# A change to a kernel

A Trainium2 kernel in Tile for eight cores. Each change is traced through the code before it is run; then its result is given, and at the end why.

## The inputs

From the reference program:

~~~python
kernel_name = 'mk_adaln_d1_jaxref_r4_58890e'
_drawn_inputs = setup_float32
def setup_float32(seed: int=0):
    np.random.seed(seed)
    _w = jnp.asarray
    def _L0_attn_setup():
        import jax, jax.numpy as jnp
        import numpy as np
        B, T, EMB, HEADS = (4, 512, 256, 16)
        CHUNK = EMB // HEADS
        key = jax.random.key(0)
        kx, kq, kk, kv, ku = jax.random.split(key, 5)
        s = CHUNK ** (-0.5)
        return {'x': jax.random.normal(kx, (B, T, EMB), jnp.float32), 'Wq': jax.random.normal(kq, (CHUNK, CHUNK), jnp.float32) * s, 'Wk': jax.random.normal(kk, (CHUNK, CHUNK), jnp.float32) * s, 'Wv': jax.random.normal(kv, (CHUNK, CHUNK), jnp.float32) * s, 'Wu': jax.random.normal(ku, (EMB, EMB), jnp.float32) * EMB ** (-0.5), 'bu': jnp.zeros((EMB,), jnp.float32)}
    _L0_attn_in = _L0_attn_setup()
    def _L0_ffn_setup():
        import jax, jax.numpy as jnp
        import numpy as np
        E = 16
        K = 4
        NG = 4
        TG = 2
        SCALE = 2.5
        NORM_TOPK = True
        H = 256
        I = 128
        SH_I = I * 2
        B, S = (2, 512)
        key = jax.random.key(0)
        ks = jax.random.split(key, 9)
        def w(k, shape, fan_in):
            return jax.random.normal(k, shape, jnp.float32) * (1.0 / np.sqrt(fan_in))
        return {'hidden_states': jax.random.normal(ks[0], (B, S, H), jnp.float32), 'gate_w': w(ks[1], (E, H), H), 'gate_bias': jnp.zeros((E,), jnp.float32), 'Wg': w(ks[2], (E, I, H), H), 'Wu': w(ks[3], (E, I, H), H), 'Wd': w(ks[4], (E, H, I), I), 'Ws_g': w(ks[5], (SH_I, H), H), 'Ws_u': w(ks[6], (SH_I, H), H), 'Ws_d': w(ks[7], (H, SH_I), SH_I)}
    _L0_ffn_in = _L0_ffn_setup()
    _L0_c = _w((lambda *s: np.random.randn(*s).astype(np.float32) * 0.05)(1, 256))
    _L0_wmod = _w((lambda *s: np.random.randn(*s).astype(np.float32) * 0.05)(256, 6 * 256) * 256 ** (-0.5))
    _d = {'L0_attn_x': _L0_attn_in['x'], 'L0_attn_Wq': _L0_attn_in['Wq'], 'L0_attn_Wk': _L0_attn_in['Wk'], 'L0_attn_Wv': _L0_attn_in['Wv'], 'L0_attn_Wu': _L0_attn_in['Wu'], 'L0_attn_bu': _L0_attn_in['bu'], 'L0_ffn_gate_w': _L0_ffn_in['gate_w'], 'L0_ffn_gate_bias': _L0_ffn_in['gate_bias'], 'L0_ffn_Wg': _L0_ffn_in['Wg'], 'L0_ffn_Wu': _L0_ffn_in['Wu'], 'L0_ffn_Wd': _L0_ffn_in['Wd'], 'L0_ffn_Ws_g': _L0_ffn_in['Ws_g'], 'L0_ffn_Ws_u': _L0_ffn_in['Ws_u'], 'L0_ffn_Ws_d': _L0_ffn_in['Ws_d'], 'L0_c': _L0_c, 'L0_wmod': _L0_wmod}
    _x0 = _d['L0_attn_x']
    _d['L0_attn_x'] = jax.random.normal(jax.random.fold_in(jax.random.key(0), 1), (1, 4096, 256), dtype=_x0.dtype)
    del _x0
    return _d
def setup_float32(seed=0):
    import zlib
    import numpy as np
    out = dict(_drawn_inputs(seed))
    spreads = {'L0_attn_bu': (0.0, 0.1), 'L0_ffn_gate_bias': (0.0, 0.1)}
    factors = {}
    for name, (base, spread) in spreads.items():
        noise = np.random.default_rng([zlib.crc32(name.encode()), seed]).standard_normal(out[name].shape)
        drawn = base * np.exp(spread * noise) if base else spread * noise
        out[name] = jnp.asarray(drawn.astype(out[name].dtype))
    for name, factor in factors.items():
        out[name] = (out[name] * factor).astype(out[name].dtype)
    return out
def setup_inputs():
    return {k: jnp.asarray(v).astype(jnp.bfloat16) for k, v in setup_float32(0).items()}
~~~

## The kernel

This version passes the check below. Parts that the changes do not touch are left out, as marked.

~~~python
from contextlib import ExitStack
import numpy as np
import ml_dtypes
from concourse import mybir, bass
from concourse.libnrt import (
    PhysicalAddress,
    get_dma_mask_from_physical,
    logical_to_physical_core_id,
)
ACT = mybir.ActivationFunctionType
ALU = mybir.AluOpType
AX = mybir.AxisListType
F32 = mybir.dt.float32
BF = mybir.dt.bfloat16
I32 = mybir.dt.int32
PE = mybir.EngineType.PE
POOL = mybir.EngineType.Pool
T, D, H, C = 4096, 256, 16, 16
NB = 32
NQ = 512
E = 16
I = 128
Q_SAFE = 1.05
def input_shard_spec():
    return {}
def _consts():
    ident = np.eye(128, dtype=np.float32)
# ... lines 28 to 40 left out
def _natmask():
    m = np.zeros((8, 128, 1024), np.float32)
    p = np.arange(128)[:, None]
    j = np.arange(1024)[None, :]
    for r in range(8):
        m[r] = j <= 8 * p + r
    return m.astype(ml_dtypes.bfloat16)
def _masks():
    m = np.zeros((8, 128, 16), np.float32)
    p = np.arange(128)[:, None]
    q = np.arange(16)[None, :]
    for r in range(8):
        m[r] = (p <= 8 * q + r).astype(np.float32)
    return m.astype(ml_dtypes.bfloat16)
def kernel(tc, ins, outs):
    nc = tc.nc
    V, S, G, P, SP = nc.vector, nc.scalar, nc.gpsimd, nc.tensor, nc.sync
# ... lines 58 to 60 left out
    mk_d = nc.inline_tensor(_masks(), name="cmask")
    nm_d = nc.inline_tensor(_natmask(), name="cnat")
    def bc(ap, shape):
        return ap.to_broadcast(shape)
    with (
        tc.sbuf_pool(name="cst", bufs=1) as cst,
        tc.sbuf_pool(name="wk", bufs=2) as wk,
        tc.sbuf_pool(name="wst", bufs=24) as wst,
        tc.sbuf_pool(name="ppa", bufs=3) as ppa,
        tc.sbuf_pool(name="ppb", bufs=2) as ppb,
        tc.sbuf_pool(name="wks", bufs=3) as wks,
        tc.sbuf_pool(name="w1", bufs=1) as w1,
        tc.sbuf_pool(name="qpool", bufs=8) as qpool,
        tc.sbuf_pool(name="hpool", bufs=1) as hpool,
        tc.sbuf_pool(name="natp", bufs=1) as natp,
    ):
        ALL = {PE, POOL, mybir.EngineType.Activation, mybir.EngineType.DVE, mybir.EngineType.SP}
        def tile_a():
            return psa.tile([128, 4, 512], F32, name="scA")
        def tile_b():
            return psb.tile([128, 3, 512], F32, name="scB")
        def tile_v():
            return psv.tile([128, 512], F32, name="pv")
# ... lines 84 to 86 left out
        where = {}
        for pi, pc in enumerate(pieces):
            for j, b in enumerate(pc):
                where[b] = (pi, j)
        region = ExitStack()
        region.enter_context(tc.manual_schedule(engines=ALL))
        if True:
            xp = {}
            xall = cst.tile([128, 32, D], BF, name="XR")
            def load_piece(pi):
                pc = pieces[pi]
                if pi == 0:
                    SP.dma_start(out=xall[:, 0, :], in_=x[0, 0:128, :])
                    pc = pc[1:]
                SP.dma_start(
                    out=xall[:, pc[0] : pc[-1] + 1, :],
                    in_=x[0, pc[0] * 128 : (pc[-1] + 1) * 128, :].rearrange("(b p) d -> p b d", p=128),
                )
                xp[pi] = [xall[:, b, :] for b in pieces[pi]]
            load_piece(0)
            crow = cst.tile([1, 256], BF, name="crow")
            S.dma_start(out=crow[:], in_=ins["L0_c"][:, :])
            wmod = cst.tile([128, 2, 1536], BF, name="wmod")
            wm = ins["L0_wmod"].rearrange("(k p) n -> p k n", p=128)
            S.dma_start(out=wmod[:, :, 0:512], in_=wm[:, :, 0:512])
            wqkv = cst.tile([16, 3, 16], BF, name="wqkv")
            for i, n in enumerate(["L0_attn_Wq", "L0_attn_Wk", "L0_attn_Wv"]):
                G.dma_start(out=wqkv[:, i, :], in_=ins[n][:, :])
            gbias = cst.tile([1, 16], BF, name="gbias")
            G.dma_start(out=gbias[:], in_=ins["L0_ffn_gate_bias"][None, :])
            cw = cst.tile([128, 512 + 2048], BF, name="cw")
# ... lines 118 to 124 left out
            xq = cst.tile([128, 4, D], BF, name="xq")
# ... lines 126 to 134 left out
            mask = cst.tile([128, 16], BF, name="mask")
# ... lines 136 to 138 left out
            VP, KT = {}, {}
            for pi, pc in enumerate(pieces):
                VP[pi] = cst.tile([128, len(pc), 16, 32], BF, name=f"V{pi}")
                if pi < 5:
                    if pi == 0:
                        ka = cst.tile([128, 8192], BF, name="KA")
# ... lines 145 to 147 left out
                else:
                    KT[pi] = cst.tile([128, len(pc), 4, 128], BF, name=f"K{pi}")[:]
            def fill_v(eng, pi):
                v32 = VP[pi][:].rearrange("p b h c -> p (b h c)").bitcast(I32).rearrange("p (b c) -> p b c", c=16)
                eng.memset(v32[:, :, 8:9], 16256)
                eng.memset(v32[:, :, 9:16], 0)
            fill_v(V, 0)
            one11 = cst.tile([1, 128], BF, name="one11")
            V.memset(one11[:], 1.0)
            warm = cst.tile([1, 8], F32, name="warm")
            G.memset(warm[:], 0.0)
            S.activation(out=warm[:], in_=warm[:], func=ACT.Exp)
            wkr = cst.tile([16, 2, 8, 32], BF, name="wkr")
            G.memset(wkr[:], 0.0)
            ql = cst.tile([128, 2, 8, 32], BF, name="ql")
            G.memset(ql[:], 0.0)
            wqr = cst.tile([16, 8, 16], BF, name="wqr")
# ... lines 165 to 169 left out
            def ln_chain(st, n, want_nb=False):
                def nt():
                    return wst.tile([128, 8], F32, name="ln")[:, 0:n]
                R = {}
# ... lines 174 to 195 left out
                return fs, R
            def weave(main, fill, at):
                for i, f in enumerate(main):
                    f()
                    if i in at and fill:
                        fill.pop(0)()
                while fill:
                    fill.pop(0)()
            th = w1.tile([1, 256], F32, name="th")
            S.activation(out=th[:], in_=crow[:], func=ACT.Tanh, scale=0.5)
            sc_c = w1.tile([1, 256], F32, name="sc_c")
            scb = w1.tile([1, 256], BF, name="scb")
            st = wk.tile([128, 8, 6], F32, name="st_k")
# ... lines 209 to 218 left out
            ctp, amp, colp, mr0, mr1, mr2, misc, ztp = (pre.tile([128, 512], F32, name=f"pre{i}") for i in range(8))
# ... lines 220 to 222 left out
            cT = cst.tile([128, 2, 128], BF, name="cT")
# ... lines 224 to 229 left out
            modr = cst.tile([128, 1536], F32, name="modr")
            rvr = cst.tile([128, 256], F32, name="rvr")
            gbiasB = cst.tile([128, 16], F32, name="gbiasB")
            mcol = cst.tile([128, 8], F32, name="mcol")
# ... lines 234 to 249 left out
            bmA = cst.tile([128, 8, 16], BF, name="bmA")
# ... lines 251 to 259 left out
            zq = w1.tile([128, 4, D], BF, name="zq")
            def v_write(pi, j, r, mean):
                V.tensor_scalar(
                    out=VP[pi][:, j, :, 0:16], in0=xp[pi][j].rearrange("p (h c) -> p h c", h=16),
                    scalar1=mean, scalar2=r, op0=ALU.subtract, op1=ALU.mult)
            def k_dma(pi):
                SP.dma_start_transpose(
                    out=KT[pi].rearrange("p b g t -> p (b g) t"), in_=VP[pi][:].rearrange("p b h c -> p (b h c)"))
            zt = ztp[:].bitcast(BF)
            zqT = hpool.tile([128, 2, NQ], BF, name="hT")
            def zq_write(k):
                for t in range(4):
                    c = slice(k * 128, (k + 1) * 128)
                    V.tensor_scalar(out=zq[:, t, c], in0=xq[:, t, c], scalar1=mq[:, t : t + 1], scalar2=rq[:, t : t + 1], op0=ALU.subtract, op1=ALU.mult)
            def zq_tr(k, zt):
                for t in range(4):
                    P.transpose(zt[:, t * 128 : (t + 1) * 128], zq[:, t, k * 128 : (k + 1) * 128], ident)
# ... lines 277 to 288 left out
            zq_tr(0, zt)
            V.tensor_scalar(out=zqT[:, 0, :], in0=zt[:, 0:512], scalar1=mcol[:, 2:3], scalar2=mcol[:, 0:1], op0=ALU.mult, op1=ALU.add)
            Q = [qpool.tile([128, NQ], BF, name="Q") for _ in range(4)]
            def q_mm(g, dst):
                P.matmul(dst, lhsT=ql[:, g // 2].rearrange("p h c -> p (h c)")[:, (g % 2) * 128 : (g % 2) * 128 + 128], rhs=zqT[:, g // 2, :], start=True, stop=True)
            qp0 = pre.tile([128, 512], F32, name="pre0")
            q_mm(0, qp0[:])
            qp1 = pre.tile([128, 512], F32, name="pre1")
            q_mm(1, qp1[:])
            S.copy(out=Q[0][:], in_=qp0[:])
            S.copy(out=Q[1][:], in_=qp1[:])
            pre_es.close()
            att_es = ExitStack()
            psa = att_es.enter_context(tc.psum_pool(name="psa", bufs=1))
            psb = att_es.enter_context(tc.psum_pool(name="psb", bufs=1))
            psv = att_es.enter_context(tc.psum_pool(name="psv", bufs=1))
            ready = {0}
            def prep_lists(bi):
                cols = [(pi, j) for pi in batches[bi] for j in range(len(pieces[pi]))]
                n = len(cols)
                stt = wk.tile([128, 8, 6], F32, name="st_k")
                stats = [
                    (lambda c=c, pi=pi, j=j: V.bn_stats(out=stt[:, c, :], in_=xp[pi][j])) for c, (pi, j) in enumerate(cols)
                ]
                chain, R = ln_chain(stt[:, 0:n, :], n)
                writes = []
                for c, (pi, j) in enumerate(cols):
                    def f(c=c, pi=pi, j=j):
                        last = j == len(pieces[pi]) - 1
                        v_write(pi, j, R["r"][:, c : c + 1], R["mean"][:, c : c + 1])
                        if last:
                            k_dma(pi)
                            ready.add(pi)
                    writes.append(f)
                return stats, chain, writes
# ... lines 324 to 354 left out
            wu_T = cst.tile([128, 2, D], BF, name="wu_T")
            bu = cst.tile([1, D], BF, name="bu")
            wgT = cst.tile([128, 2, 18, I], BF, name="wgT")
            wuT = cst.tile([128, 2, 18, I], BF, name="wuT")
            wdT = cst.tile([128, 18, D], BF, name="wdT")
            gwT = cst.tile([128, 2, 16], BF, name="gwT")
            def late_loads():
                G.dma_start(out=bu[:], in_=ins["L0_attn_bu"][None, :])
                G.dma_start(out=cw[:, 512:2560], in_=cb_d[:, 512:2560])
            def weight_transposes():
                SP.dma_start_transpose(out=wu_T[:], in_=ins["L0_attn_Wu"][:, :])
                SP.dma_start_transpose(out=gwT[:], in_=ins["L0_ffn_gate_w"][:, :])
                for n, sn, dst in (("Wg", "Ws_g", wgT), ("Wu", "Ws_u", wuT)):
                    SP.dma_start_transpose(
                        out=dst[:, :, 0:16, :].rearrange("p k e i -> p k (e i)"),
                        in_=ins["L0_ffn_" + n].rearrange("e i h -> (e i) h"))
                    SP.dma_start_transpose(
                        out=dst[:, :, 16:18, :].rearrange("p k e i -> p k (e i)"), in_=ins["L0_ffn_" + sn][:, :])
                SP.dma_start_transpose(
                    out=wdT[:, 0:16, :].rearrange("p e d -> p (e d)").unsqueeze(1), in_=ins["L0_ffn_Wd"].rearrange("e h i -> (e h) i"))
                SP.dma_start_transpose(out=wdT[:, 16:18, :], in_=ins["L0_ffn_Ws_d"][:, :])
            gaB = cst.tile([128, D], F32, name="gaB")
            gbB = cst.tile([128, D], F32, name="gbB")
            gbI = cst.tile([128, 2, D], BF, name="gbI")
            wuv = cst.tile([128, 4, D], BF, name="wuv")
            vl = w1.tile([128, 2, 256], BF, name="vl")
            oh = w1.tile([1, 128], BF, name="oh")
            def clampg(dst, src):
                ab = w1.tile([128, D], F32, name="cg")
                sg_ = w1.tile([128, D], F32, name="cs")
                V.tensor_scalar(out=ab[:], in0=src, scalar1=-1.0, scalar2=None, op0=ALU.mult)
                V.tensor_tensor(out=ab[:], in0=src, in1=ab[:], op=ALU.max)
                V.tensor_scalar(out=sg_[:], in0=src, scalar1=0.0, scalar2=2.0, op0=ALU.is_ge, op1=ALU.mult)
                V.tensor_scalar(out=sg_[:], in0=sg_[:], scalar1=-1.0, scalar2=None, op0=ALU.add)
                V.scalar_tensor_tensor(out=dst[:], in0=ab[:], scalar=0.25, in1=sg_[:], op0=ALU.max, op1=ALU.mult)
            def mod_cols():
                V.tensor_scalar(out=mcol[:, 6:8], in0=mcol[:, 6:8], scalar1=1.0, scalar2=None, op0=ALU.add)
                ut = w1.tile([128, 2, 8, 16], F32, name="ut")
                uc = w1.tile([128, 2], F32, name="uc")
                rvm = w1.tile([128, 8, 16], F32, name="rvm")
# ... lines 395 to 411 left out
            def fold_wuv(gs):
                pm = tile_b()
                for i, g in enumerate(gs):
                    P.matmul(pm[:, i, 0:256], lhsT=vl[:, g // 2, (g % 2) * 128 : (g % 2) * 128 + 128], rhs=wu_T[:, g // 2, :], start=True, stop=(g != 0))
                    if g == 0:
                        P.matmul(pm[:, i, 0:256], lhsT=oh[:], rhs=bu[:], start=False, stop=True)
                for i, g in enumerate(gs):
                    V.tensor_tensor(out=wuv[:, g, :], in0=pm[:, i, 0:256], in1=gaB[:], op=ALU.mult)
            tri = cst.tile([128, 2, 4, 4], F32, name="tri")
            gbh = cst.tile([128, 16], F32, name="gbh")
            def router_consts():
                V.tensor_scalar(out=gbh[:], in0=gbiasB[:], scalar1=0.5, scalar2=None, op0=ALU.add)
                V.memset(tri[:], 0.0)
                for j in range(4):
                    if j > 0:
                        V.memset(tri[:, 0, j, 0:j], 1.0)
                    if j < 3:
                        V.memset(tri[:, 1, j, j + 1 : 4], 1.0)
            qm = cst.tile([128, 8], F32, name="qm")
            flag = cst.tile([1, 1], I32, name="flag")
            flags = []
            def guard_max(g):
                V.tensor_reduce(out=qm[:, g : g + 1], in_=Q[g][:], axis=AX.X, op=ALU.max)
                V.tensor_reduce(out=qm[:, 4 + g : 5 + g], in_=Q[g][:], axis=AX.X, op=ALU.min)
            def guard_flag():
                qb = w1.tile([128, 8], BF, name="qb")
                V.tensor_scalar(out=qb[:, 0:4], in0=qm[:, 0:4], scalar1=Q_SAFE, scalar2=None, op0=ALU.is_gt)
                V.tensor_scalar(out=qb[:, 4:8], in0=qm[:, 4:8], scalar1=-Q_SAFE, scalar2=None, op0=ALU.is_lt)
                q1 = w1.tile([128, 1], F32, name="q1")
                V.tensor_reduce(out=q1[:], in_=qb[:], axis=AX.X, op=ALU.add)
                q2 = w1.tile([128, 1], BF, name="q2")
                V.tensor_copy(out=q2[:], in_=q1[:])
                pm = tile_b()
                P.matmul(pm[0:1, 0, 0:1], lhsT=q2[:], rhs=q2[:], start=True, stop=True)
                V.tensor_scalar(out=flag[:], in0=pm[0:1, 0, 0:1], scalar1=0.5, scalar2=None, op0=ALU.is_gt)
            def guard_load():
                flags.append(nc.values_load(
                    flag[0:1, 0:1], min_val=0, max_val=1,
                    skip_runtime_bounds_check_because="a comparison wrote 0 or 1, and only a branch reads it"))
            def gb_diag():
                router_consts()
                V.memset(gbI[:], 0.0)
                for k in range(2):
                    V.tensor_tensor(out=gbI[:, k, k * 128 : (k + 1) * 128], in0=ident, in1=gbB[:, k * 128 : (k + 1) * 128], op=ALU.mult)
            def fold_wd(j):
                V.tensor_tensor(
                    out=wdT[:, 2 * j : 2 * j + 2, :], in0=wdT[:, 2 * j : 2 * j + 2, :],
                    in1=bc(gbB[:].unsqueeze(1), [128, 2, D]), op=ALU.mult)
# ... lines 460 to 473 left out
            nch = len(gch)
            def emit_qk(ci):
                g, kind, ch = chunks[ci]
                sc = tile_a() if kind == "A" else tile_b()
                for u in range(2):
                    for j, (s, hh) in enumerate(ch):
                        if u >= len(s):
                            continue
                        off = sum(NQ - 16 * b for b in s[:u])
                        b = s[u]
                        nb_ = NQ - 16 * b
                        pi, jj = where[b]
                        P.matmul(
                            sc[:, j, off : off + nb_],
                            lhsT=KT[pi][32 * hh : 32 * hh + 17, jj, g, :],
                            rhs=Q[g][32 * hh : 32 * hh + 17, 16 * b : NQ],
                            start=True, stop=True, tile_position=(32 * hh, 0), skip_group_check=True,
                        )
                return sc
            def emit_exp(ci, sc, shifted=False):
                g, kind, ch = chunks[ci]
                n = len(ch)
                w = sum(NQ - 16 * b for b in ch[0][0])
                pt = ppa.tile([128, 4, 512], BF, name="ptA") if kind == "A" else ppb.tile([128, 3, 512], BF, name="ptB")
                S.activation(out=pt[:, 0:n, 0:w], in_=sc[:, 0:n, 0:w], func=ACT.Exp)
                def mul_mask(ap, n):
                    mk = bc(mask[:].unsqueeze(1), [128, n, 16])
                    if shifted:
                        V.scalar_tensor_tensor(out=ap, in0=ap, scalar=3e38, in1=mk, op0=ALU.min, op1=ALU.mult)
                    else:
                        G.tensor_tensor(out=ap, in0=ap, in1=mk, op=ALU.mult)
                mul_mask(pt[:, 0:n, 0:16], n)
                js = 0
                while js < n:
                    s = ch[js][0]
                    je = js
                    while je < n and ch[je][0] is s:
                        je += 1
                    if len(s) > 1:
                        o = NQ - 16 * s[0]
                        mul_mask(pt[:, js:je, o : o + 16], je - js)
                    js = je
                return pt
            def emit_pv(ci, pt, acc):
                g, kind, ch = chunks[ci]
                last = ci % nch == nch - 1
                for u in range(2):
                    for j, (s, hh) in enumerate(ch):
                        if u >= len(s):
                            continue
                        off = sum(NQ - 16 * b for b in s[:u])
                        b = s[u]
                        nb_ = NQ - 16 * b
                        pi, jj = where[b]
                        P.matmul(
                            acc[32 * hh : 32 * hh + 32, 16 * b : NQ],
                            lhsT=VP[pi][:, jj, 4 * g + hh, :],
                            rhs=pt[:, j, off : off + nb_],
                            start=(b == 0), stop=last, tile_position=(0, 32 * hh), skip_group_check=True,
                        )
            On = []
            def finish_group(acc, on=None):
                ot = wk.tile([128, 16, 32], F32, name="ot")
                V.transpose(ot[:].rearrange("p a b -> p (a b)"), acc[:])
                rl = wk.tile([128, 16, 1], F32, name="rl")
                V.reciprocal(out=rl[:], in_=ot[:, :, 16:17])
                om = wk.tile([128, 16, 32], BF, name="om")
                V.tensor_tensor(out=om[:], in0=ot[:], in1=bc(rl[:], [128, 16, 32]), op=ALU.mult)
                if on is None:
                    on = qpool.tile([128, NQ], BF, name="Q")
                    On.append(on)
                V.transpose(on[:], om[:].rearrange("p a b -> p (a b)"))
            NCH = len(chunks)
            side = {4: [late_loads], nch + 1: [lambda: clampg(gaB, modr[:, 512:768])], nch + 3: [mod_cols],
                    nch + 6: [lambda: fold_wuv([0])], nch + 8: [lambda: fold_wuv([1])],
                    nch + 10: [lambda: fold_wuv([2])], nch + 12: [lambda: fold_wuv([3])],
                    nch + 15: [lambda: clampg(gbB, modr[:, 1280:1536])], 2 * nch + 1: [gb_diag]}
            for j in range(9):
                side[2 * nch + 3 + 2 * j] = [lambda j=j: fold_wd(j)]
            def alloc_recv():
                rv_ = cst.tile([128, 32, D], BF, name="XR")
                recv.extend(rv_[:, 8 * t : 8 * t + 8, :] for t in range(4))
            def clear_recv(t):
                V.memset(recv[t].rearrange("p r d -> p (r d)").bitcast(F32), 0.0)
# ... lines 558 to 569 left out
            for ci in range(NCH):
# ... lines 571 to 580 left out
                while prepping:
# ... lines 582 to 585 left out
                    if next(prep, "end") == "end":
                        prepping = False
                        weight_transposes()
                for f in side.get(ci, []):
                    f()
                if ci == 1:
                    qp = tile_b()
                    zq_tr(1, qp[:, 0, :].bitcast(BF))
                elif ci == 2:
                    scs[3] = emit_qk(3)
                    scs[4] = emit_qk(4)
                elif ci + 2 < NCH:
                    scs[ci + 2] = emit_qk(ci + 2)
                emit_pv(ci, pt, acc)
                if ci % nch == nch - 1:
                    finish_group(acc)
            S.activation(out=warm[:], in_=warm[:], func=ACT.Silu)
            region.close()
        with tc.If(flags[0] > 0):
            nmask = cst.tile([128, 1536], F32, name="modr")[:, 0:1024]
            nmb = cst.tile([128, 2, 1536], BF, name="wmod")[:, 0, 0:1024]
            SP.dma_start(out=nmb, in_=nm_d[bass.ds(pid, 1)].rearrange("o p m -> (o p) m"))
            V.tensor_scalar(out=nmask, in0=nmb, scalar1=-1.0, scalar2=1e30, op0=ALU.add, op1=ALU.mult)
            for g in range(4):
                for t in range(4):
                    neg = natp.tile([128, 128], BF, name="neg")
                    V.memset(neg[:], 0.0)
                    for hh in range(4):
                        mx = natp.tile([128, 8], F32, name="mx")
                        for i in range(2 * t + 2):
                            sn = psv.tile([128, 512], F32, name="pv")
                            for c in range(4):
                                pi, jj = where[4 * i + c]
                                P.matmul(
                                    sn[:, 128 * c : 128 * c + 128],
                                    lhsT=Q[g][32 * hh : 32 * hh + 17, 128 * t : 128 * t + 128],
                                    rhs=KT[pi][32 * hh : 32 * hh + 17, jj, g, :],
                                    start=True, stop=True, tile_position=(32 * hh, 0), skip_group_check=True)
                            if i < 2 * t:
                                V.tensor_reduce(out=mx[:, i : i + 1], in_=sn[:], axis=AX.X, op=ALU.max)
                            else:
                                sm_ = wk.tile([128, 16, 32], F32, name="ot")[:].rearrange("p a b -> p (a b)")
                                j = i - 2 * t
                                V.tensor_tensor(out=sm_, in0=sn[:], in1=nmask[:, 512 * j : 512 * j + 512], op=ALU.add)
                                V.tensor_reduce(out=mx[:, i : i + 1], in_=sm_, axis=AX.X, op=ALU.max)
                        m1 = natp.tile([128, 1], F32, name="m1")
                        V.tensor_reduce(out=m1[:], in_=mx[:, 0 : 2 * t + 2], axis=AX.X, op=ALU.max)
                        V.tensor_scalar(out=neg[:, 32 * hh + 16 : 32 * hh + 17], in0=m1[:], scalar1=-1.0, scalar2=None, op0=ALU.mult)
                    tp = psv.tile([128, 512], F32, name="pv")[:].bitcast(BF)
                    P.transpose(tp[:, 0:128], neg[:], ident)
                    V.tensor_tensor(out=Q[g][:, 128 * t : 128 * t + 128], in0=tp[:, 0:128], in1=Q[g][:, 128 * t : 128 * t + 128], op=ALU.add)
                acc = tile_v()
                for ci in range(g * nch, (g + 1) * nch):
                    emit_pv(ci, emit_exp(ci, emit_qk(ci), True), acc)
                finish_group(acc, On[g])
        region = ExitStack()
        region.enter_context(tc.manual_schedule(engines=ALL))
        if True:
            att_es.close()
            ta_es = ExitStack()
            pta = ta_es.enter_context(tc.psum_pool(name="pta", bufs=1))
            x1 = cst.tile([128, 4, D], F32, name="x1")
            st2 = wk.tile([128, 8, 6], F32, name="st_k")
            ap_ = [pta.tile([128, 512], F32, name=f"ap{t}")[:, 0:256] for t in range(4)]
            for t in range(4):
                P.matmul(ap_[t], lhsT=ident, rhs=xq[:, t, :], start=True, stop=False)
                for g in range(3):
                    P.matmul(ap_[t], lhsT=On[g][:, t * 128 : (t + 1) * 128], rhs=wuv[:, g, :], start=False, stop=False)
            for t in range(4):
                P.matmul(ap_[t], lhsT=On[3][:, t * 128 : (t + 1) * 128], rhs=wuv[:, 3, :], start=False, stop=True)
                V.bn_stats(out=st2[:, t, :], in_=ap_[t])
            fs, R2 = ln_chain(st2[:, 0:4, :], 4, want_nb=True)
            for f in fs:
                f()
            hT = hpool.tile([128, 2, NQ], BF, name="hT")
            zt2 = [pta.tile([128, 1024], BF, name=f"zt{k}") for k in range(2)]
            z2 = []
            for t in range(4):
                z = cst.tile([128, D], BF, name=f"z2{t}")
                if t % 2 == 0:
                    V.tensor_scalar(out=z[:], in0=ap_[t], scalar1=R2["mean"][:, t : t + 1], scalar2=R2["r"][:, t : t + 1], op0=ALU.subtract, op1=ALU.mult)
                else:
                    S.activation(out=z[:], in_=ap_[t], func=ACT.Identity, scale=R2["r"][:, t : t + 1], bias=R2["nb"][:, t : t + 1])
                z2.append(z)
            for k in range(2):
                for t in (0, 2, 1, 3):
                    P.transpose(zt2[k][:, t * 128 : (t + 1) * 128], z2[t][:, k * 128 : (k + 1) * 128], ident)
            V.tensor_scalar(out=hT[:, 0, :], in0=zt2[0][:, 0:512], scalar1=mcol[:, 6:7], scalar2=mcol[:, 4:5], op0=ALU.mult, op1=ALU.add)
            S.activation(out=hT[:, 1, :], in_=zt2[1][:, 0:512], func=ACT.Identity, scale=mcol[:, 7:8], bias=mcol[:, 5:6])
            for t in range(4):
                S.copy(out=x1[:, t, :], in_=ap_[t])
            ta_es.close()
            tb_es = ExitStack()
            py = tb_es.enter_context(tc.psum_pool(name="py", bufs=2))
            ph = tb_es.enter_context(tc.psum_pool(name="ph", bufs=3))
            def hgu(e):
                hp = ph.tile([128, 2, 512], F32, name="hp")
                for j, w in enumerate((wgT, wuT)):
                    for k in range(2):
                        P.matmul(hp[:, j, :], lhsT=w[:, k, e, :], rhs=hT[:, k, :], start=(k == 0), stop=(k == 1))
                return hp
            def silu(hp):
                sl = wks.tile([128, NQ], BF, name="sl")
                S.activation(out=sl[:], in_=hp[:, 0, :], func=ACT.Silu)
                return sl
            lg = py.tile([128, 512], F32, name="yp")
            for t in range(4):
                for k in range(2):
                    P.matmul(lg[:, t * 16 : t * 16 + 16], lhsT=hT[:, k, t * 128 : (t + 1) * 128], rhs=gwT[:, k, :], start=(k == 0), stop=(k == 1), skip_group_check=True)
            th4 = wk.tile([128, 4, 16], F32, name="th4")
            S.activation(out=th4[:], in_=lg[:, 0:64].rearrange("p (t e) -> p t e", t=4), func=ACT.Tanh, scale=0.5)
            early = [16, 17, 0]
            hps = {e: hgu(e) for e in early}
            sls = {e: silu(hps[e]) for e in early}
            sf = wk.tile([128, 4, 16], F32, name="sf")
            V.scalar_tensor_tensor(out=sf[:], in0=th4[:], scalar=0.5, in1=bc(gbh[:].unsqueeze(1), [128, 4, 16]), op0=ALU.mult, op1=ALU.add)
            sg = wk.tile([128, 4, 16], F32, name="sg")
            V.tensor_scalar(out=sg[:], in0=th4[:], scalar1=0.5, scalar2=0.5, op0=ALU.mult, op1=ALU.add)
            s4 = sf[:].rearrange("p t (g a b) -> p (t g) a b", g=4, a=2)
            t1 = wk.tile([128, 16, 2], F32, name="t1")
            t2 = wk.tile([128, 16, 2], F32, name="t2")
            g1 = wk.tile([128, 16], F32, name="g1")
            g2 = wk.tile([128, 16], F32, name="g2")
            g3 = wk.tile([128, 16], F32, name="g3")
# ... lines 710 to 716 left out
            ca_ = wk.tile([128, 16, 4], F32, name="ca_")
            cb_ = wk.tile([128, 16, 4], F32, name="cb_")
# ... lines 719 to 724 left out
            cm = wk.tile([128, 16, 8], F32, name="cm")
# ... lines 726 to 729 left out
            rk = wk.tile([128, 16, 1], F32, name="rk")
            V.tensor_reduce(out=rk[:], in_=cm[:], axis=AX.X, op=ALU.add)
            pen = wk.tile([128, 16, 1], F32, name="pen")
            V.tensor_scalar(out=pen[:], in0=rk[:], scalar1=1.5, scalar2=-1e30, op0=ALU.is_gt, op1=ALU.mult)
            mf = wk.tile([128, 4, 16], F32, name="mf")
# ... lines 735 to 737 left out
            cwt = wk.tile([128, 4, 16], F32, name="cwt")
            top = wk.tile([128, 4, 8], F32, name="top")
            mr = wk.tile([128, 4, 16], F32, name="mr")
# ... lines 741 to 746 left out
            sm = wk.tile([128, 4, 1], F32, name="sm")
            V.tensor_reduce(out=sm[:], in_=cwt[:], axis=AX.X, op=ALU.add)
            V.tensor_scalar(out=sm[:], in0=sm[:], scalar1=1e-20, scalar2=None, op0=ALU.add)
            V.reciprocal(out=sm[:], in_=sm[:])
            cwb = wk.tile([128, 4, 16], BF, name="cwb")
            V.scalar_tensor_tensor(out=cwb[:], in0=cwt[:], scalar=2.5, in1=bc(sm[:], [128, 4, 16]), op0=ALU.mult, op1=ALU.mult)
            cwT_ps = py.tile([128, 512], F32, name="yp")[:].bitcast(BF)
            for t in range(4):
                P.transpose(cwT_ps[0:16, t * 128 : (t + 1) * 128], cwb[:, t, :], ident)
            cwT = w1.tile([16, NQ], BF, name="cwT")
            V.tensor_copy(out=cwT[:], in_=cwT_ps[0:16, 0:512])
            fin = [cst.tile([128, D], BF, name=f"fin{t}") for t in range(4)]
            def down_h(yp, t, first):
                for k in range(2):
                    P.matmul(yp, lhsT=hT[:, k, t * 128 : (t + 1) * 128], rhs=gbI[:, k, :], start=(first and k == 0), stop=False, skip_group_check=True)
            def down(yp, t, e, a, last):
                P.matmul(yp, lhsT=a[:, t * 128 : (t + 1) * 128], rhs=wdT[:, e, :], start=False, stop=last, skip_group_check=True)
            def final(yp, t):
                V.tensor_tensor(out=fin[t][:], in0=yp, in1=x1[:, t, :], op=ALU.add)
            acts, cwf = [], {}
            pend = []
            def cw_pair(e):
                hp = ph.tile([128, 2, 512], F32, name="hp")
                for j in range(2):
                    P.matmul(hp[:, j, :], lhsT=sel[0:16, e + j, :], rhs=cwT[:], start=True, stop=True)
                cf = wk.tile([128, 2, NQ], BF, name="cwf")
                S.copy(out=cf[:], in_=hp[:])
                cwf[e], cwf[e + 1] = cf[:, 0, :], cf[:, 1, :]
            def act_of(e, hp, sl):
                i = len(acts)
                if i % 3 == 0:
                    act_of.at = cst.tile([128, 3, 16, 32], BF, name=f"V{1 + i // 3}")
                a = act_of.at[:, i % 3].rearrange("p h c -> p (h c)")
                if e < 16:
                    tt = wk.tile([128, NQ], BF, name="tt")
                    V.tensor_tensor(out=tt[:], in0=hp[:, 1, :], in1=sl[:], op=ALU.mult)
                    V.tensor_tensor(out=a, in0=tt[:], in1=cwf[e], op=ALU.mult)
                else:
                    V.tensor_tensor(out=a, in0=hp[:, 1, :], in1=sl[:], op=ALU.mult)
                acts.append((e, a))
                pend.append((e, a))
            def down_step():
                for t in range(2):
                    down(yp01[t], t, *pend[0], False)
                pend.pop(0)
            act_of(16, hps[16], sls[16])
            act_of(17, hps[17], sls[17])
            cw_pair(0)
            act_of(0, hps[0], sls[0])
            yp01 = [py.tile([128, 512], F32, name="yp")[:, 0:256] for _ in range(2)]
            for e in range(1, 16):
                hp = hgu(e)
                sl = silu(hp)
                if e == 1:
                    for t in range(2):
                        down_h(yp01[t], t, True)
                if e % 2 == 1 and e < 15:
                    cw_pair(e + 1)
                down_step()
                act_of(e, hp, sl)
            for i, (e, a) in enumerate(pend):
                for t in range(2):
                    down(yp01[t], t, e, a, i == len(pend) - 1)
            for t in range(2):
                final(yp01[t], t)
            for t in range(2, 4):
                yp = ph.tile([128, 2, 512], F32, name="hp")[:, 0, 0:256]
                down_h(yp, t, True)
                for i, (e, a) in enumerate(acts):
                    down(yp, t, e, a, i == 17)
                final(yp, t)
            tb_es.close()
        region.close()
        with tc.collective(replica_groups=[list(range(8))], shared_outs=recv, sems=4) as cc:
            for arm in tc.SwitchCoreId([POOL]):
                rank = arm.logical % 8
# ... lines 823 to 843 left out
~~~

## The check

Each version is built for the chip and then run in the instruction-level simulator with its race detector on. The run must end, and the outputs must be finite and agree with the reference within bounds. A version can fail by a data race, a semaphore race, a deadlock, NaN or inf, wrong values, a read of memory that it has not written, or a refusal by the build. The simulator fills memory that was never written with NaN and refuses most reads of bytes that still belong to an earlier tile. Tile gives a tile its slot at its first write; tiles of one tag take their slots in the order in which the code first writes them, while other ready work may be reordered; a deadlock over slots is found when the kernel is built.

## Change 1, to the kernel above

~~~diff
--- before.py
+++ after.py
@@ -66,8 +66,6 @@
         tc.sbuf_pool(name="cst", bufs=1) as cst,
         tc.sbuf_pool(name="wk", bufs=2) as wk,
         tc.sbuf_pool(name="wst", bufs=24) as wst,
-        tc.sbuf_pool(name="ppa", bufs=3) as ppa,
-        tc.sbuf_pool(name="ppb", bufs=2) as ppb,
         tc.sbuf_pool(name="wks", bufs=3) as wks,
         tc.sbuf_pool(name="w1", bufs=1) as w1,
         tc.sbuf_pool(name="qpool", bufs=8) as qpool,
@@ -299,9 +297,12 @@
             S.copy(out=Q[1][:], in_=qp1[:])
             pre_es.close()
             att_es = ExitStack()
-            psa = att_es.enter_context(tc.psum_pool(name="psa", bufs=1))
-            psb = att_es.enter_context(tc.psum_pool(name="psb", bufs=1))
             psv = att_es.enter_context(tc.psum_pool(name="psv", bufs=1))
+            psab_es = ExitStack()
+            ppa = psab_es.enter_context(tc.sbuf_pool(name="ppa", bufs=3))
+            ppb = psab_es.enter_context(tc.sbuf_pool(name="ppb", bufs=2))
+            psa = psab_es.enter_context(tc.psum_pool(name="psa", bufs=1))
+            psb = psab_es.enter_context(tc.psum_pool(name="psb", bufs=1))
             ready = {0}
             def prep_lists(bi):
                 cols = [(pi, j) for pi in batches[bi] for j in range(len(pieces[pi]))]
@@ -531,17 +532,14 @@
                             rhs=pt[:, j, off : off + nb_],
                             start=(b == 0), stop=last, tile_position=(0, 32 * hh), skip_group_check=True,
                         )
-            On = []
-            def finish_group(acc, on=None):
+            On = [qpool.tile([128, NQ], BF, name="Q") for _ in range(4)]
+            def finish_group(acc, on):
                 ot = wk.tile([128, 16, 32], F32, name="ot")
                 V.transpose(ot[:].rearrange("p a b -> p (a b)"), acc[:])
                 rl = wk.tile([128, 16, 1], F32, name="rl")
                 V.reciprocal(out=rl[:], in_=ot[:, :, 16:17])
                 om = wk.tile([128, 16, 32], BF, name="om")
                 V.tensor_tensor(out=om[:], in0=ot[:], in1=bc(rl[:], [128, 16, 32]), op=ALU.mult)
-                if on is None:
-                    on = qpool.tile([128, NQ], BF, name="Q")
-                    On.append(on)
                 V.transpose(on[:], om[:].rearrange("p a b -> p (a b)"))
             NCH = len(chunks)
             side = {4: [late_loads], nch + 1: [lambda: clampg(gaB, modr[:, 512:768])], nch + 3: [mod_cols],
@@ -598,50 +596,12 @@
                     scs[ci + 2] = emit_qk(ci + 2)
                 emit_pv(ci, pt, acc)
                 if ci % nch == nch - 1:
-                    finish_group(acc)
+                    finish_group(acc, On[ci // nch])
+            psab_es.close()
+            region.close()
+        fin = [cst.tile([128, D], BF, name=f"fin{t}") for t in range(4)]
+        def tail():
             S.activation(out=warm[:], in_=warm[:], func=ACT.Silu)
-            region.close()
-        with tc.If(flags[0] > 0):
-            nmask = cst.tile([128, 1536], F32, name="modr")[:, 0:1024]
-            nmb = cst.tile([128, 2, 1536], BF, name="wmod")[:, 0, 0:1024]
-            SP.dma_start(out=nmb, in_=nm_d[bass.ds(pid, 1)].rearrange("o p m -> (o p) m"))
-            V.tensor_scalar(out=nmask, in0=nmb, scalar1=-1.0, scalar2=1e30, op0=ALU.add, op1=ALU.mult)
-            for g in range(4):
-                for t in range(4):
-                    neg = natp.tile([128, 128], BF, name="neg")
-                    V.memset(neg[:], 0.0)
-                    for hh in range(4):
-                        mx = natp.tile([128, 8], F32, name="mx")
-                        for i in range(2 * t + 2):
-                            sn = psv.tile([128, 512], F32, name="pv")
-                            for c in range(4):
-                                pi, jj = where[4 * i + c]
-                                P.matmul(
-                                    sn[:, 128 * c : 128 * c + 128],
-                                    lhsT=Q[g][32 * hh : 32 * hh + 17, 128 * t : 128 * t + 128],
-                                    rhs=KT[pi][32 * hh : 32 * hh + 17, jj, g, :],
-                                    start=True, stop=True, tile_position=(32 * hh, 0), skip_group_check=True)
-                            if i < 2 * t:
-                                V.tensor_reduce(out=mx[:, i : i + 1], in_=sn[:], axis=AX.X, op=ALU.max)
-                            else:
-                                sm_ = wk.tile([128, 16, 32], F32, name="ot")[:].rearrange("p a b -> p (a b)")
-                                j = i - 2 * t
-                                V.tensor_tensor(out=sm_, in0=sn[:], in1=nmask[:, 512 * j : 512 * j + 512], op=ALU.add)
-                                V.tensor_reduce(out=mx[:, i : i + 1], in_=sm_, axis=AX.X, op=ALU.max)
-                        m1 = natp.tile([128, 1], F32, name="m1")
-                        V.tensor_reduce(out=m1[:], in_=mx[:, 0 : 2 * t + 2], axis=AX.X, op=ALU.max)
-                        V.tensor_scalar(out=neg[:, 32 * hh + 16 : 32 * hh + 17], in0=m1[:], scalar1=-1.0, scalar2=None, op0=ALU.mult)
-                    tp = psv.tile([128, 512], F32, name="pv")[:].bitcast(BF)
-                    P.transpose(tp[:, 0:128], neg[:], ident)
-                    V.tensor_tensor(out=Q[g][:, 128 * t : 128 * t + 128], in0=tp[:, 0:128], in1=Q[g][:, 128 * t : 128 * t + 128], op=ALU.add)
-                acc = tile_v()
-                for ci in range(g * nch, (g + 1) * nch):
-                    emit_pv(ci, emit_exp(ci, emit_qk(ci), True), acc)
-                finish_group(acc, On[g])
-        region = ExitStack()
-        region.enter_context(tc.manual_schedule(engines=ALL))
-        if True:
-            att_es.close()
             ta_es = ExitStack()
             pta = ta_es.enter_context(tc.psum_pool(name="pta", bufs=1))
             x1 = cst.tile([128, 4, D], F32, name="x1")
@@ -676,7 +636,7 @@
                 S.copy(out=x1[:, t, :], in_=ap_[t])
             ta_es.close()
             tb_es = ExitStack()
-            py = tb_es.enter_context(tc.psum_pool(name="py", bufs=2))
+            py = tb_es.enter_context(tc.psum_pool(name="py", bufs=1))
             ph = tb_es.enter_context(tc.psum_pool(name="ph", bufs=3))
             def hgu(e):
                 hp = ph.tile([128, 2, 512], F32, name="hp")
@@ -688,7 +648,7 @@
                 sl = wks.tile([128, NQ], BF, name="sl")
                 S.activation(out=sl[:], in_=hp[:, 0, :], func=ACT.Silu)
                 return sl
-            lg = py.tile([128, 512], F32, name="yp")
+            lg = tile_v()
             for t in range(4):
                 for k in range(2):
                     P.matmul(lg[:, t * 16 : t * 16 + 16], lhsT=hT[:, k, t * 128 : (t + 1) * 128], rhs=gwT[:, k, :], start=(k == 0), stop=(k == 1), skip_group_check=True)
@@ -755,7 +715,6 @@
                 P.transpose(cwT_ps[0:16, t * 128 : (t + 1) * 128], cwb[:, t, :], ident)
             cwT = w1.tile([16, NQ], BF, name="cwT")
             V.tensor_copy(out=cwT[:], in_=cwT_ps[0:16, 0:512])
-            fin = [cst.tile([128, D], BF, name=f"fin{t}") for t in range(4)]
             def down_h(yp, t, first):
                 for k in range(2):
                     P.matmul(yp, lhsT=hT[:, k, t * 128 : (t + 1) * 128], rhs=gbI[:, k, :], start=(first and k == 0), stop=False, skip_group_check=True)
@@ -763,6 +722,7 @@
                 P.matmul(yp, lhsT=a[:, t * 128 : (t + 1) * 128], rhs=wdT[:, e, :], start=False, stop=last, skip_group_check=True)
             def final(yp, t):
                 V.tensor_tensor(out=fin[t][:], in0=yp, in1=x1[:, t, :], op=ALU.add)
+            ats = tb_es.enter_context(tc.sbuf_pool(name="ats", bufs=1)).tile([128, 18, NQ], BF, name="ats")
             acts, cwf = [], {}
             pend = []
             def cw_pair(e):
@@ -774,9 +734,7 @@
                 cwf[e], cwf[e + 1] = cf[:, 0, :], cf[:, 1, :]
             def act_of(e, hp, sl):
                 i = len(acts)
-                if i % 3 == 0:
-                    act_of.at = cst.tile([128, 3, 16, 32], BF, name=f"V{1 + i // 3}")
-                a = act_of.at[:, i % 3].rearrange("p h c -> p (h c)")
+                a = ats[:, i, :]
                 if e < 16:
                     tt = wk.tile([128, NQ], BF, name="tt")
                     V.tensor_tensor(out=tt[:], in0=hp[:, 1, :], in1=sl[:], op=ALU.mult)
@@ -793,7 +751,7 @@
             act_of(17, hps[17], sls[17])
             cw_pair(0)
             act_of(0, hps[0], sls[0])
-            yp01 = [py.tile([128, 512], F32, name="yp")[:, 0:256] for _ in range(2)]
+            yp01 = [tile_v()[:, 0:256], py.tile([128, 512], F32, name="yp")[:, 0:256]]
             for e in range(1, 16):
                 hp = hgu(e)
                 sl = silu(hp)
@@ -816,7 +774,55 @@
                     down(yp, t, e, a, i == 17)
                 final(yp, t)
             tb_es.close()
-        region.close()
+        with tc.If(flags[0] > 0, preferred_fallthrough_block=False) as cmp:
+            with (
+                tc.psum_pool(name="psa2", bufs=1) as psa,
+                tc.psum_pool(name="psb2", bufs=1) as psb,
+                tc.sbuf_pool(name="ppa2", bufs=3) as ppa,
+                tc.sbuf_pool(name="ppb2", bufs=2) as ppb,
+            ):
+                nmask = cst.tile([128, 1536], F32, name="modr")[:, 0:1024]
+                nmb = cst.tile([128, 2, 1536], BF, name="wmod")[:, 0, 0:1024]
+                SP.dma_start(out=nmb, in_=nm_d[bass.ds(pid, 1)].rearrange("o p m -> (o p) m"))
+                V.tensor_scalar(out=nmask, in0=nmb, scalar1=-1.0, scalar2=1e30, op0=ALU.add, op1=ALU.mult)
+                for g in range(4):
+                    for t in range(4):
+                        neg = natp.tile([128, 128], BF, name="neg")
+                        V.memset(neg[:], 0.0)
+                        for hh in range(4):
+                            mx = natp.tile([128, 8], F32, name="mx")
+                            for i in range(2 * t + 2):
+                                sn = psv.tile([128, 512], F32, name="pv")
+                                for c in range(4):
+                                    pi, jj = where[4 * i + c]
+                                    P.matmul(
+                                        sn[:, 128 * c : 128 * c + 128],
+                                        lhsT=Q[g][32 * hh : 32 * hh + 17, 128 * t : 128 * t + 128],
+                                        rhs=KT[pi][32 * hh : 32 * hh + 17, jj, g, :],
+                                        start=True, stop=True, tile_position=(32 * hh, 0), skip_group_check=True)
+                                if i < 2 * t:
+                                    V.tensor_reduce(out=mx[:, i : i + 1], in_=sn[:], axis=AX.X, op=ALU.max)
+                                else:
+                                    sm_ = wk.tile([128, 16, 32], F32, name="ot")[:].rearrange("p a b -> p (a b)")
+                                    j = i - 2 * t
+                                    V.tensor_tensor(out=sm_, in0=sn[:], in1=nmask[:, 512 * j : 512 * j + 512], op=ALU.add)
+                                    V.tensor_reduce(out=mx[:, i : i + 1], in_=sm_, axis=AX.X, op=ALU.max)
+                            m1 = natp.tile([128, 1], F32, name="m1")
+                            V.tensor_reduce(out=m1[:], in_=mx[:, 0 : 2 * t + 2], axis=AX.X, op=ALU.max)
+                            V.tensor_scalar(out=neg[:, 32 * hh + 16 : 32 * hh + 17], in0=m1[:], scalar1=-1.0, scalar2=None, op0=ALU.mult)
+                        tp = psv.tile([128, 512], F32, name="pv")[:].bitcast(BF)
+                        P.transpose(tp[:, 0:128], neg[:], ident)
+                        V.tensor_tensor(out=Q[g][:, 128 * t : 128 * t + 128], in0=tp[:, 0:128], in1=Q[g][:, 128 * t : 128 * t + 128], op=ALU.add)
+                    acc_ = tile_v()
+                    for ci in range(g * nch, (g + 1) * nch):
+                        emit_pv(ci, emit_exp(ci, emit_qk(ci), True), acc_)
+                    finish_group(acc_, On[g])
+            with tc.manual_schedule(engines=ALL):
+                tail()
+        with cmp.Else():
+            with tc.manual_schedule(engines=ALL):
+                tail()
+        att_es.close()
         with tc.collective(replica_groups=[list(range(8))], shared_outs=recv, sems=4) as cc:
             for arm in tc.SwitchCoreId([POOL]):
                 rank = arm.logical % 8
~~~

### Trace

1. The diff, hunk by hunk.
- Pools `ppa` and `ppb` leave the outer `with`.
- `psv` now opens first in `att_es`. A new `psab_es` holds `ppa`, `ppb`, `psa` and `psb`.
- `On` becomes four `qpool` tiles of tag `Q` made before the loop, and `finish_group(acc, on)` takes one of them.
- The loop passes `On[ci // nch]`. `psab_es` and the region close after it.
- `fin` moves ahead of a new function `tail()`, which begins with the Silu warm-up.
- The old `tc.If` block goes away here.
- `py` has one buffer, and `lg` comes from `tile_v()`.
- `acts` move from tags `V1` to `V6` into `ats`, a `[128, 18, 512]` BF tile in a pool of `tb_es`.
- `yp01` is one `psv` tile and one `py` tile.
- The If returns with pools `psa2`, `psb2`, `ppa2`, `ppb2`, the retry and `tail()`. An Else runs `tail()` alone. `att_es` closes after both.

2. PSUM banks; a partition has 8 of 2 KiB.
- Attention: `psv` 1, `psa` `[128, 4, 512]` F32 4, `psb` 3, so 8.
- `tail`, first part: `ap0` to `ap3` take 4 and `zt0`, `zt1` (1024 BF = 2048 bytes) take 2. With `psv` that is 7.
- Second part: `py` 1, `ph` 3 × 2 = 6, `psv` 1, so 8.
- Retry: `psa2` 4, `psb2` 3, `psv` 1, so 8.

The reduction of `py` to one buffer is what makes room for `psv`; every phase fits.

3. SBUF. Removed from the outer pools: `ppa` 3 × 4 × 512 × 2 = 12288 bytes and `ppb` 2 × 3 × 512 × 2 = 6144, together 18432. `ats` takes 18 × 512 × 2 = 18432. `ppa2` and `ppb2` take 18432 too, and their `with` ends before `tail()` opens `ats`. The three never coexist, so the peak does not grow. `On` stays at 4 of the 8 `Q` slots, beside the 4 of `Q`.

4. Name binding. Do `tile_a`, `tile_b` and `emit_exp` see the retry's pools? They read `psa`, `psb`, `ppa` and `ppb` as variables of `kernel`, and the `with ... as psa` stands in `kernel`, so the call in the retry finds `psa2`. The first use of `ppa` printed is `emit_exp`, called after the pool opens. Inside `tail`, `pta`, `py`, `ph`, `x1`, `hT` and `cb_` are local and assigned before use; `fin`, `On`, `wuv`, `xq`, `gbI`, `warm` are only read as names. `acc_` in the retry and `cmp` collide with nothing printed.

5. `psv`, one slot. In the region, group 3's `acc` is last read by `V.transpose(ot..., acc[:])`. On the Else path `lg` follows, read by the Tanh into `th4`. Next is `yp01[0]`, first written by `down_h(yp01[0], 0, True)` at `e == 1`, and last read by `final(yp01[0], 0)`. On the If path `sn`, `tp` and `acc_` come first, each consumed before the next one's first write: `sn` by a reduce or an add, `tp` by the add into `Q[g]`, `acc_` by `finish_group`. Could `lg` wait on something behind itself? Tanh stands before the activations of `early`, and its input is complete after 8 matmuls, so nothing circular appears.

6. `py`, one slot. `cwT_ps` is written by four transposes and read by `V.tensor_copy(out=cwT[:], ...)`. `yp01[1]` is first written at `e == 1`, after `cw_pair(0)` has already used `cwT` on the PE queue. The copy does not depend on `yp01[1]`. No cycle.

7. Bank flags. `yp01[0]` starts with `start=True` at `k == 0`, which by the Trainium skill's page on PSUM clears the written-bits of the whole bank in the quadrants touched, so leftovers of `lg` do not add in. Only one accumulation group lives in each of the two banks. `yp01[0]` and `yp01[1]` lie in different banks, so there is no cross-clearing.

8. `ats` indices. `i = len(acts)`: trip 0 is `e = 16` at `ats[:, 0, :]`, trip 1 is 17, trip 2 is `e = 0`, and the last is `e = 15` at index 17. The slice is `[128, 512]`, as `down` wants with `a[:, t * 128 : ...]`. Each section is written once by VectorE before `down` reads it. The bytes belonged to `ppa`/`ppb`; their last readers are the `emit_pv` matmuls, which precede the tail on PE, and the pool reuse is the same closing and opening that carries `pta` into `py`. VectorE's wait for those matmuls is Tile's to emit.

9. `V1` to `V6`. Removing their reuse leaves `VP` and `KT` whole for the retry, which still reads them, since the tail no longer takes their slots on either path.

10. Repeated tags over both branches. `x1`, `z20` to `z23`, `hT` and `cwT` have one slot and are made twice. All reads of the If copy lie within the If's `tail`; the last of `x1` is `final(yp, 3)`. So the Else copy finds its predecessor complete in code order. Does a wait in Else count an increment made only in If? Tile generates these semaphores, and nothing printed sets one by hand; an unseen builder rule is no ground for a fault.

11. `fin`. Its first write is in the If's `tail`, the second set of writes in the Else's. The tiles are made before both, so one name and one address serve the collective whichever branch runs. Exactly one branch runs and all four are written by `final`: `t = 0, 1` from `yp01`, `t = 2, 3` from `ph`. The later collective reads written bytes (its lines are partly left out).

12. `On` order. First writes of tag `Q` run `Q[0]` to `Q[3]`, then `On[0]` at `ci = nch - 1` through `On[3]`. Eight slots serve eight tiles, so no release is needed. The retry's `finish_group(acc_, On[g])` rewrites `On[g]` before `tail` reads it on PE.

13. Reused `modr` and `wmod` in the If. `gaB` and `gbB` are copied out by `clampg` in the region, and the printed tail reads neither original. Also, the matmul of `P` and the readers of one bank stay ordered by tile dependencies. `prep_all`, `ln_chain` and `mod_cols` are partly left out; no printed call to them changes.

14. Weighing. Banks add to exactly 8 and SBUF is exchanged byte for byte. No stale read or circular slot wait turned up. The riskiest access is the write of `fin` and `ats` in two exclusive branches; making `fin` before both, and `tb_es.close()` at the end of `tail()`, closes it. What remains is how the builder joins the branches, which leaves some chance of a build refusal or deadlock. The forecast is a pass.

Verdict before the run: it passes the check (chance of passing: 73 in 100).

### Result

The version passed the check.

## Why change 1 passed

A near version deadlocked:

~~~text
concourse.bass_interp.DeadlockException: Deadlock detected!
Tile V1_6350 (needed by I-6351, InstTensorTensor from kernel.py::744) is waiting for a slot of tag 'V1' (without tag= or offset=, a tile's tag is its name) of pool 'cst' (bufs=1); all of that tag's slots are held by V1_161.
Tile hp_6353 (needed by I-6354, InstMatmult from kernel.py::730) is waiting for a slot of tag 'hp' (without tag= or offset=, a tile's tag is its name) of pool 'ph' (bufs=3); all of that tag's slots are held by hp_6268, hp_6273, hp_6278.
If the tiles on a line above must be live at the same time, raise bufs= for their tag or give some of them another tag.
[cut]
~~~

From that version to this one:

~~~diff
--- before.py
+++ after.py
@@ -67,6 +67,4 @@
         tc.sbuf_pool(name="wk", bufs=2) as wk,
         tc.sbuf_pool(name="wst", bufs=24) as wst,
-        tc.sbuf_pool(name="ppa", bufs=3) as ppa,
-        tc.sbuf_pool(name="ppb", bufs=2) as ppb,
         tc.sbuf_pool(name="wks", bufs=3) as wks,
         tc.sbuf_pool(name="w1", bufs=1) as w1,
@@ -302,4 +300,6 @@
             psv = att_es.enter_context(tc.psum_pool(name="psv", bufs=1))
             psab_es = ExitStack()
+            ppa = psab_es.enter_context(tc.sbuf_pool(name="ppa", bufs=3))
+            ppb = psab_es.enter_context(tc.sbuf_pool(name="ppb", bufs=2))
             psa = psab_es.enter_context(tc.psum_pool(name="psa", bufs=1))
             psb = psab_es.enter_context(tc.psum_pool(name="psb", bufs=1))
@@ -723,4 +723,5 @@
             def final(yp, t):
                 V.tensor_tensor(out=fin[t][:], in0=yp, in1=x1[:, t, :], op=ALU.add)
+            ats = tb_es.enter_context(tc.sbuf_pool(name="ats", bufs=1)).tile([128, 18, NQ], BF, name="ats")
             acts, cwf = [], {}
             pend = []
@@ -734,7 +735,5 @@
             def act_of(e, hp, sl):
                 i = len(acts)
-                if i % 3 == 0:
-                    act_of.at = cst.tile([128, 3, 16, 32], BF, name=f"V{1 + i // 3}")
-                a = act_of.at[:, i % 3].rearrange("p h c -> p (h c)")
+                a = ats[:, i, :]
                 if e < 16:
                     tt = wk.tile([128, NQ], BF, name="tt")
@@ -777,5 +776,10 @@
             tb_es.close()
         with tc.If(flags[0] > 0, preferred_fallthrough_block=False) as cmp:
-            with tc.psum_pool(name="psa2", bufs=1) as psa, tc.psum_pool(name="psb2", bufs=1) as psb:
+            with (
+                tc.psum_pool(name="psa2", bufs=1) as psa,
+                tc.psum_pool(name="psb2", bufs=1) as psb,
+                tc.sbuf_pool(name="ppa2", bufs=3) as ppa,
+                tc.sbuf_pool(name="ppb2", bufs=2) as ppb,
+            ):
                 nmask = cst.tile([128, 1536], F32, name="modr")[:, 0:1024]
                 nmb = cst.tile([128, 2, 1536], BF, name="wmod")[:, 0, 0:1024]
~~~

The place most likely to break was the output of `act_of`. In the original kernel it took tags `V1` to `V6` of `cst`, which hold `VP[1]` to `VP[6]`. That was safe because the retry ended before the tail began: the tail stood after the whole `tc.If`, so nothing later needed `VP`.

Here `tail()` is called inside both arms, and the retry's `emit_pv` reads `VP[pi]` inside the If. The near version kept `act_of.at = cst.tile(..., name=f"V{1 + i // 3}")`. The build then stopped: `V1_6350`, needed by the VectorE `I-6351`, waits for the one slot of `V1`, still held by `V1_161`. That blocks the first `act_of`, so `hp_6268`, `hp_6273` and `hp_6278` are not released, and `hp_6353`, likely that of `cw_pair(0)`, waits behind them. Likely `V1_161`, made outside the If and read in one arm, gets its release only outside the arms; the message names the holder but not that rule.

The passing line is `a = ats[:, i, :]`: `ats` is a new tag, so no tail waits for a `VP` slot. Its 18432 bytes match what `ppa` and `ppb` give back (12288 + 6144) when `psab_es` closes. `ppa2` and `ppb2` close before the If's `tail()`. That such reuse is what made space suffice is likely; no run shows it.

On a chip. No chip run of this version is shown, and a pass in the simulator leaves that open.

The trace in hindsight. The forecast was right. Steps 3 and 9 carry it. Step 9 saw that the tail no longer takes the slots of `V1` to `V6`, but treated this as keeping data whole for the retry; the near version shows that the slot itself was the danger, a deadlock at build time. Step 14 named `fin` and `ats` as riskiest, short of that cause.

One clause is false: step 9 says that the tail no longer takes the slots of `KT`, but the old `act_of` took only `V1` to `V6`, which hold `VP`; and since the retry stands before `tail()` in the If, the old reuse would not have overwritten `VP` before the retry read it either. Steps 8 and 12 rest on guesses: no address of `ats` is printed, and the writes of `Q[2]` and `Q[3]` are not in the printed lines. Steps 10 and 14 left open how the builder joins the branches; the pass settles that this layout builds and runs. Whether the simulated run took the If arm is not shown.

To carry over. When code that recycles one-slot tags moves into the arms of a `tc.If`, check whether a tile made outside still holds such a slot and is read inside an arm; here a fresh tag, paid for by closing other pools, avoided the wait.
